# A change to a kernel

A Trainium2 kernel in raw Bass. Each change is traced through the code before it is run; then its result is given, and at the end why.

## The inputs

From the reference program:

~~~python
kernel_name = 'mk_cond_seq_d4_seqx_r4_68aaa9'
~~~

The reference program's inputs, by name, type and shape:

~~~text
x: float32 [16, 256, 256]
cond_256: float32 [16, 64]
fside_BxS_0: float32 [16, 256]
L0_cond_Wd: float32 [128, 256]
L0_cond_bd: float32 [128]
L0_cond_Wu: float32 [256, 128]
L0_cond_bu: float32 [256]
L0_cond_Wdd: float32 [32768, 64]
L0_cond_bdd: float32 [32768]
L0_cond_Wdu: float32 [32768, 64]
L0_cond_bdu: float32 [32768]
L1_cond_weight: float32 [256]
L1_cond_bias: float32 [256]
L1_cond_lin_w: float32 [256, 64]
L1_cond_lin_b: float32 [256]
L2_cond_W_t1: float32 [256, 64]
L2_cond_b_t1: float32 [256]
L2_cond_W_t2: float32 [256, 256]
L2_cond_b_t2: float32 [256]
L2_cond_W_c: float32 [1536, 256]
L2_cond_b_c: float32 [1536]
L2_cond_W_qkv: float32 [768, 256]
L2_cond_b_qkv: float32 [768]
L2_cond_W_o: float32 [256, 256]
L2_cond_b_o: float32 [256]
L2_cond_W_f1: float32 [1024, 256]
L2_cond_b_f1: float32 [1024]
L2_cond_W_f2: float32 [256, 1024]
L2_cond_b_f2: float32 [256]
L3_cond_norm_w: float32 [256, 64]
L3_cond_up_w: float32 [2048, 256]
L3_cond_down_w: float32 [256, 1024]
~~~

## The kernel

This version passes the check below. Parts that the changes do not touch are left out, as marked.

~~~python
from contextlib import ExitStack
import concourse.bass as bass
from concourse import mybir
F32 = mybir.dt.float32
F32R = mybir.dt.float32r
BF16 = mybir.dt.bfloat16
ALU = mybir.AluOpType
ACT = mybir.ActivationFunctionType
AX = mybir.AxisListType
P = 128
NB = 16
L = 256
D = 256
BN = 128
HC = 64
NH = 16
DH = D // NH
FF = 1024
RT = L // P
KT = D // P
FT = FF // P
NCH = 16
CHC = BN * D // NCH
QTS = 4
HALF = 512
DELTA = 0.1
EPS_LN = 1e-5
EPS_RMS = 1e-6
Q_MIN = 1e-5
ROUND = 1.5 * 2.0 ** 23
KQ = 3 * DH
KM = KQ + 2
PE_A = ["down", "up", "ht", "q", "k", "v"]
PE_S = [f"s{u}" for u in range(NH)]
PE_M = [f"m{g}" for g in range(4)]
# ... lines 36 to 46 stand in the diff
DVE_M = [f"{part}{g}" for g in range(4) for part in ("hi", "lo")]
DVE_O = ["rec0", "norm0", "rec1", "norm1"]
DVE_C = ["gate1", "st0", "st1", "ag0", "ag1", "n0", "n1", "gate2"]
DVE_D = ["h0", "h1", "amax0", "step0", "inv0", "back0", "ra0", "rb0",
         "h2", "h3", "amax1", "step1", "inv1", "back1", "ra1", "rb1", "y0", "y1"]
POOL_A = ["xbu", "ve0", "rs0", "w2", "x1", "xr", "ve1", "rs1", "lo"]
POOL_C = ["x2", "xr", "ve", "rs", "lo", "x3"]
POOL_D = ["ve", "rs", "lo"]
def at(steps, name, b):
    return b * len(steps) + (steps.index(name) + 1)
# ... lines 57 to 71 stand in the diff
    "POOL": """
        A.down A.up C.proj C.ln A.lna C.ht A.ln A.ht C.g3 C.xt""".split(),
  },
  "one": {
    "SP": """
        B.m0 A.load B.m1 B.m2 B.m3 A.k""".split(),
    "PE": """
        A.down A.up B.s0 B.s1 B.s2 B.s3 B.m0 B.s4 B.s5 B.s6 B.s7 A.ht B.m1 B.t0 B.s8 B.t1 B.s9 A.q B.t2 B.s10 B.o0 B.t3
        B.s11 B.o1 A.k B.t4 B.m2 B.t5 B.o2 B.s12 B.o3 A.v B.t6 B.o4 B.s13 B.t7 B.o5 B.s14 B.o6 B.o7 B.s15 B.t8 B.m3 B.t9
        B.t10 B.o8 B.t11 B.o9 B.t12 B.o10 B.t13 B.t14 B.o11 B.t15 B.o12 B.o13 B.o14 B.o15""".split(),
    "ACT": """
        A.down A.ht B.t0 B.t1 A.q B.t2 B.t3 B.t4 A.k B.t5 A.v B.t6 B.t7 B.t8 B.t9 B.t10 B.t11 B.t12 B.t13 B.t14 B.t15""".split(),
    "DVE": """
        A.up B.s0 B.s1 A.lna B.s2 B.s3 B.m0 A.ln B.s4 B.s5 A.lnb B.s6 B.s7 B.m1 B.s8 B.s9 B.s10 B.s11 B.m2 A.q B.s12 A.k
        B.s13 B.s14 A.cur B.s15 B.o7 B.m3 B.o15""".split(),
    "POOL": """
        A.down A.up A.lna A.ln A.ht""".split(),
  },
  "two": {
    "SP": """
        C.ot B.m0 A.load B.m1 B.m2 B.m3 A.k""".split(),
    "PE": """
        A.down C.ot A.up C.proj B.s0 B.s1 B.s2 B.s3 B.m0 C.ht B.s4 B.s5 C.f0 B.s6 B.s7 C.f1 C.f2 A.ht B.m1 B.s8 C.f3 B.t0
        B.s9 A.q B.t1 B.t2 B.s10 B.o0 B.t3 B.s11 A.k B.m2 B.t4 B.o1 B.o2 B.o3 B.t5 B.s12 A.v B.t6 B.s13 B.o4 C.g0 B.o5 B.t7
        B.o6 B.s14 B.o7 B.t8 B.s15 C.g1 B.t9 B.m3 B.t10 B.o8 B.o9 C.g2 B.t11 B.t12 B.o10 B.o11 B.t13 C.g3 B.o12 B.o13 B.t14
        B.t15 C.xt B.o14 B.o15""".split(),
    "ACT": """
        A.down C.ot C.ht C.f0 C.f1 A.ht C.f2 C.f3 B.t0 B.t1 B.t2 B.t3 A.q B.t4 A.k B.t5 B.t6 A.v B.t7 B.t8 B.t9 B.t10 B.t11
        B.t12 B.t13 B.t14 B.t15 C.xt""".split(),
    "DVE": """
        A.up C.proj B.s0 B.s1 B.s2 C.ln A.lna B.s3 C.lnb B.m0 A.ln B.s4 B.s5 A.lnb B.s6 B.s7 B.m1 B.s8 B.s9 B.s10 B.s11 B.m2
        A.q A.k B.s12 B.s13 B.s14 A.cur B.o7 B.s15 B.m3 C.g3 B.o15""".split(),
    "POOL": """
        A.down A.up C.proj C.ln A.lna A.ln C.ht A.ht C.g3 C.xt""".split(),
# ... lines 106 to 120 stand in the diff
    "POOL": """
        C.proj C.ln C.ht C.g3 C.xt""".split(),
  },
}
OWN_ORDER = {1: "one", 2: "two", NB: "drain"}
def order(slices, a, b, c, d):
    on = {"A": a, "B": b, "C": c, "D": d}
    out = []
    for name in slices:
        what = name[2:].rstrip("0123456789")
        if on[name[0]]:
            out.append((name[0], what, int(name[2 + len(what):] or 0)))
    return out
def cond_seq_kernel(nc, xT, x, hyper, base, cols, k64, rows, w_qkv, w_o, w_f1, w_f2, w_up, w_down, out,
                    rows_scratch, cur_scratch, qk_scratch):
    ctx = ExitStack()
    with ctx:
        def sb(name, shape, dt):
            return ctx.enter_context(nc.sbuf_tensor(name, shape, dt))
        def sem(name):
            return ctx.enter_context(nc.semaphore(name))
        wqkv_hi = sb("wqkv_hi", [P, KT, 3 * D], F32R)
        wqkv_lo_at = nc.sbuf_base
        wqkv_lo = sb("wqkv_lo", [P, KT, 3 * D], F32R)
        wf1_hi = sb("wf1_hi", [P, KT, FF], F32R)
        wf1_lo_at = nc.sbuf_base
        wf1_lo = sb("wf1_lo", [P, KT, FF], F32R)
# ... lines 148 to 151 left out
        wf2 = sb("wf2", [P, FT, D], F32)
        wq3 = sb("wq3", [P, FT, D], BF16)
# ... lines 154 to 157 left out
        identb = sb("identb", [P, P], BF16)
# ... lines 159 to 187 left out
        mvA = sb("mvA", [P, RT, 2], F32)
        rsA = sb("rsA", [P, 2, RT], F32)
        nmax = sb("nmax", [P, 2, 8], F32)
        m_hi = sb("m_hi", [8, 2, P], F32R)
        m_lo = sb("m_lo", [8, 2, P], F32R)
        Pr = sb("Pr", [P, 3, 2 * L], F32)
        rec = sb("rec", [P, RT, 8], F32)
        o_t = sb("o_t", [P, RT, D], F32)
        oT = sb("oT", [P, KT, L], F32)
        xc = sb("xc", [P, RT, D], F32)
        xcr = sb("xcr", [P, RT, D], F32)
        stC = sb("stC", [P, RT, 6], F32)
        mvC = sb("mvC", [P, RT, 2], F32)
        rsC = sb("rsC", [P, 2, RT], F32)
        hC = sb("hC", [P, KT, L], F32)
        hC_hi = sb("hC_hi", [P, KT, L], F32R)
        hC_lo = sb("hC_lo", [P, KT, L], F32R)
        G = sb("G", [P, FT, L], F32)
        x3 = sb("x3", [P, 2, RT, D], F32)
        hD = sb("hD", [P, KT, L], F32)
        hD_hi = sb("hD_hi", [P, KT, L], F32R)
        hD_lo = sb("hD_lo", [P, KT, L], F32R)
        sq = sb("sq", [P, D], F32)
        gl_at = nc.sbuf_base
        gl = sb("gl", [P, 2, HALF], F32)
        hd = sb("hd", [P, FF], F32)
        ssD = sb("ssD", [P, RT], F32)
# ... lines 215 to 221 stand in the diff
            t = nc.alloc_sbuf_tensor_at(name, shape, dt, offset=stage_at)
            stage_at += 4 * words
            return t
        hyp = staged("hyp", [P, 4, CHC], F32, 4 * CHC)
        gen = staged("gen", [2 * NB, 4, CHC], F32, 4 * CHC)
        wc = staged("wc", [P, KT, 6 * D], F32, KT * 6 * D)
        base_t = staged("base_t", [P, 2, 2, D], F32, 4 * D)
        condbd = staged("condbd", [P, 2 * NB], F32, 2 * NB)
        c64 = staged("c64", [HC, NB + 3 * D], F32, NB + 3 * D)
        wt2 = staged("wt2", [P, KT, D], F32, KT * D)
        side = staged("side", [P, KT, NB], F32, KT * NB)
        zb = staged("zb", [P, 4, KT, NB], F32, 4 * KT * NB)
        s1 = staged("s1", [P, KT, NB], F32, KT * NB)
        s2 = staged("s2", [P, KT, NB], F32, KT * NB)
        assert stage_at <= nc.sbuf_base, (stage_at, nc.sbuf_base)
        row_t = nc.alloc_sbuf_tensor_at("row_t", [NB, 8 * D], F32, offset=wup_lo_at)
        tb = nc.alloc_sbuf_tensor_at("tb", [NB, 8, D], F32, offset=wup_lo_at + 32 * D)
        wqkv_raw = nc.alloc_sbuf_tensor_at("wqkv_raw", [P, KT * 3 * D], F32, offset=wqkv_lo_at)
        wf1_raw = nc.alloc_sbuf_tensor_at("wf1_raw", [P, KT * FF], F32, offset=wf1_lo_at)
        wup_raw = nc.alloc_sbuf_tensor_at("wup_raw", [P, KT * 2 * FF], F32, offset=wup_lo_at)
        wdn_raw = nc.alloc_sbuf_tensor_at("wdn_raw", [P, FT * D], F32, offset=gl_at)
        bank = [ctx.enter_context(nc.psum_tensor(f"bank{i}", [P, HALF], F32)) for i in range(8)]
        F_BANK = [bank[5], bank[1], bank[2], bank[5]]
        S_BANK = [bank[3 * (u % 2)] if u < 8 else bank[0] for u in range(NH)]
        pe_a, pe_s, pe_m, pe_t, pe_o, pe_c, pe_d = (sem(f"pe_{s}") for s in "asmtocd")
        act_a, act_t, act_c, act_d = (sem(f"act_{s}") for s in "atcd")
        dve_a, dve_s, dve_m, dve_o, dve_c, dve_d = (sem(f"dve_{s}") for s in "asmocd")
        pool_a, pool_c, pool_d = (sem(f"pool_{s}") for s in "acd")
        xT_in, x_in, cur_in, tA_in, tC_in = (sem(f"{s}_in") for s in ("xT", "x", "cur", "tA", "tC"))
        qh_out, ql_out, kh_out, kl_out = (sem(f"{s}_out") for s in ("qh", "ql", "kh", "kl"))
# ... lines 252 to 257 stand in the diff
        small_in, k64_in, side_in, row_in, wt2_in, wc_in, cond_in, base_in = (
            sem(f"{s}_in") for s in ("small", "k64", "side", "row", "wt2", "wc", "cond", "base"))
        wqkv_in, wo_in, wf1_in, wup_in, wf2_in, wdn_in = (sem(f"{s}_in") for s in ("wqkv", "wo", "wf1", "wup", "wf2", "wdn"))
        act_w, dve_w, pe_w, prep, zero = sem("act_w"), sem("dve_w"), sem("pe_w"), sem("prep"), sem("zero")
        cur_ready = sem("cur_ready")
        pre_pe, pre_act, ones_set = sem("pre_pe"), sem("pre_act"), sem("ones_set")
        rows_out, cond_clear = sem("rows_out"), sem("cond_clear")
        block = ctx.enter_context(nc.Block())
        PREP = ["z1", "d1", "r1", "s1", "z2a", "z2", "d2", "r2", "s2", "mod", "scale3", "tbl", "a12", "co",
                "tb1", "tb2", "c", "a1co", "a2bf", "w2", "identb"]
        PRE_PE = ["t1", "t2", "mod", "s3", "tb", "a12", "co"]
        ACT_W = ["qkv", "f1", "up"]
        DVE_W = ["base", "qkv", "f1", "up", "wabs", "mean", "inv", "wround", "wclip", "wq"]
        def turns(eng, body, engine, before={}):
            full = ORDERS["full"][engine]
            def alone(t):
                slices = order(ORDERS[OWN_ORDER.get(t, "full")][engine], t < NB, 1 <= t <= NB, 2 <= t <= NB + 1, t >= 3)
                if (t, None) in before:
                    before[t, None]()
                first = 0
                for k, one in enumerate(slices):
                    if (t, one) in before:
                        body(t, t % 2, slices[first:k])
                        before[t, one]()
                        first = k
                body(t, t % 2, slices[first:])
            for t in range(4):
                alone(t)
# ... lines 286 to 290 left out
        def past(eng, sem_, steps, name, b, back):
            if not isinstance(b, int) or b >= back:
                eng.wait_ge(sem_, at(steps, name, b - back))
        @block.sync
        def _(sp):
# ... lines 296 to 322 left out
                    generated(i, s)
            sp.dma_start(base_t[:, :, :, :].rearrange("p a b c -> p (a b c)"), base).then_inc(base_in, 16)
            sp.wait_ge(prep, PREP.index("a2bf") + 1)
            sp.dma_start(rows_scratch, tb[:, 0:5, :]).then_inc(rows_out, 16)
            def load_rows(b):
                sp.dma_start(xT_t[:, :, :], xT[bass.ds(b, 1)].rearrange("o p a b -> (o p) a b")).then_inc(xT_in, 16)
                sp.dma_start(x_t[:, :, :], x[bass.ds(b, 1)].rearrange("o p a b -> (o p) a b")).then_inc(x_in, 16)
            def load_weights(b):
                sp.dma_start(cur[:, :].rearrange("p (s n) -> p s n", s=2),
                             cur_scratch[:, bass.ds(b, 1)].rearrange("s o p n -> (o p) s n")).then_inc(cur_in, 16)
                sp.dma_start(tA[:, :, :].rearrange("p a b -> p (a b)"),
                             rows_scratch[bass.ds(b, 1), 0:2, :].rearrange("o a b -> o (a b)").to_broadcast([P, 2 * D])).then_inc(tA_in, 16)
            load_rows(0)
            for s in range(4):
                generated(NCH // 4 - 1, s)
            sp.wait_ge(rows_out, 16)
            for s in range(4):
                sp.wait_ge(gen_out[s], 16 * (NCH // 4))
            load_weights(0)
            sp.dma_start(wqkv_raw[:, :], w_qkv).then_inc(wqkv_in, 16)
            sp.wait_ge(prep, len(PREP))
            sp.dma_start(wf1_raw[:, :], w_f1).then_inc(wf1_in, 16)
            sp.dma_start(wup_raw[:, :], w_up).then_inc(wup_in, 16)
            def late_weights():
                sp.dma_start(wf2[:, :, :].rearrange("p k n -> p (k n)"), w_f2).then_inc(wf2_in, 16)
                sp.dma_start(wdn_raw[:, :], w_down).then_inc(wdn_in, 16)
            def turn(t, par, slices):
                a, b, c = t, t - 1, t - 2
                index = lambda v: v if isinstance(v, int) else sp.snap(v)
                upcoming, gated, stored = index(t + 1), index(t - 2), index(t - 3)
                value = lambda v: v if isinstance(v, int) else sp.to_reg(v)
                xT_used, x_read, x_used = value(at(PE_A, "up", a)), value(at(POOL_A, "xr", a)), value(at(DVE_A, "x0", a))
                for stage, what, n in slices:
                    if (stage, what) == ("A", "k"):
                        for parts, ready_hi, ready_lo, outs, w in (
                                ((q_hi, q_lo), "qhi1", "qlo1", (qh_out, ql_out), 0),
                                ((k_hi, k_lo), "khi1", "klo1", (kh_out, kl_out), 2)):
                            sp.wait_ge(act_a, at(ACT_A, ready_hi, a))
                            sp.dma_start(qk_scratch[w], parts[0][:, :, :].rearrange("p a b -> p (a b)").bitcast(F32)).then_inc(outs[0], 16)
                            sp.wait_ge(dve_a, at(DVE_A, ready_lo, a))
                            sp.dma_start(qk_scratch[w + 1], parts[1][:, :, :].rearrange("p a b -> p (a b)").bitcast(F32)).then_inc(outs[1], 16)
                        for outs, dst, srcs, arrived in (((qh_out, ql_out), Qp, (0, 0, 1), qp_in), ((kh_out, kl_out), Kp, (2, 3, 2), kp_in)):
                            sp.wait_ge(outs[0], 16 * a + 16)
                            sp.wait_ge(outs[1], 16 * a + 16)
                            if not isinstance(a, int) or a >= 2:
                                sp.wait_ge(pe_t, at(PE_T, "t15", a - 2))
                            for half in range(2):
                                for r, w in enumerate(srcs):
                                    sp.dma_start(
                                        dst[64 * half + DH * r:64 * half + DH * (r + 1), par, :, :].rearrange("d (j c) n -> d j (c n)", j=4).bitcast(F32),
                                        qk_scratch[w, 64 * half:64 * half + 64, :].rearrange("(j d) n -> d j n", j=4)).then_inc(arrived, 16)
                    elif (stage, what) == ("B", "m"):
                        sp.wait_ge(dve_m, at(DVE_M, f"lo{n}", b))
                        for half in range(2):
                            for row, part in ((KQ, m_hi), (KQ + 1, m_lo)):
                                src = part[4 * half:4 * half + 4, n % 2, :]
                                sp.dma_start(Qp[64 * half + row:64 * half + row + 1, 1 - par, 2 * n:2 * n + 2, :].bitcast(F32),
                                             src.bitcast(F32)).then_inc(mx_in[n], 16)
                    elif (stage, what) == ("A", "load"):
                        if not isinstance(t, int) or t + 1 < NB:
                            sp.wait_ge(pe_a, xT_used)
                            sp.wait_ge(pool_a, x_read)
                            sp.wait_ge(dve_a, x_used)
                            load_weights(upcoming)
                            load_rows(upcoming)
                    elif (stage, what) == ("C", "ot"):
                        past(sp, dve_c, DVE_C, "gate2", c, 1)
# ... lines 390 to 395 stand in the diff
            turns(sp, turn, "SP", {(1, None): late_weights})
            for r in range(RT):
                sp.wait_ge(y_out[r], 16 * NB)
        @block.tensor
        def _(pe):
            def three(dst, lhs, rhs, first, last):
                for i, (l, r) in enumerate(((lhs[0], rhs[0]), (lhs[1], rhs[0]), (lhs[0], rhs[1]))):
                    mm = pe.matmul(dst, l, r, start=first and i == 0, stop=last and i == 2)
                return mm
            def generate(i, s):
                pe.wait_ge(hyp_in[s], i * 16 + 16)
                for q in range(QTS):
                    if not isinstance(i, int) or i or s:
                        pe.wait_ge(gen_act if q % 2 == 0 else gen_dve, i * 8 + (2 * s + q // 2 - 1))
                    pe.matmul(bank[q][0:2 * NB, :], condbd[:, :], hyp[:, s, q * HALF:(q + 1) * HALF], start=True, stop=True).then_inc(hyp_mm, 1)
            pe.wait_ge(k64_in, 16)
            for m in range(KT):
                mm = pe.matmul(bank[4][:, m * NB:(m + 1) * NB], c64[:, NB + m * P:NB + (m + 1) * P], c64[:, 0:NB], start=True, stop=True)
            mm.then_inc(pre_pe, 1)
            pe.wait_ge(cond_in, 32)
            generate(0, 0)
            pe.wait_ge(wt2_in, 16)
            pe.wait_ge(prep, PREP.index("s1") + 1)
            for m in range(KT):
                for k in range(KT):
                    mm = pe.matmul(bank[5][:, m * NB:(m + 1) * NB], wt2[:, k, m * P:(m + 1) * P], s1[:, k, :], start=k == 0, stop=k == KT - 1)
            mm.then_inc(pre_pe, 1)
            generate(0, 1)
            pe.wait_ge(wc_in, 16)
            pe.wait_ge(prep, PREP.index("s2") + 1)
# ... lines 426 to 439 left out
            pe.wait_ge(prep, PREP.index("mod") + 1)
# ... lines 441 to 447 left out
            pe.wait_ge(prep, len(PREP))
            def with_qkv():
                pe.wait_ge(dve_w, at(DVE_W, "qkv", 0))
            def with_f1():
                pe.wait_ge(dve_w, at(DVE_W, "f1", 0))
# ... lines 453 to 458 left out
            def turn(t, par, slices):
                a, b, c, d = t, t - 1, t - 2, t - 3
                with_c = any(s[0] == "C" for s in slices)
# ... lines 462 to 550 left out
                def c_ot():
                    pe.wait_ge(dve_o, at(DVE_O, "norm1", c))
                    past(pe, dve_c, DVE_C, "gate2", c, 1)
                    if isinstance(c, int) and c == 0:
# ... lines 555 to 559 left out
                def c_proj():
                    pe.wait_ge(act_c, at(ACT_C, "ot", c))
# ... lines 562 to 571 left out
                def c_f(n):
                    if n == 0:
                        pe.wait_ge(pool_c, at(POOL_C, "lo", c))
                    if n == 3:
                        pe.wait_ge(act_c, at(ACT_C, "gelu1", c))
# ... lines 577 to 579 left out
                                       (hC_hi[:, k, :], hC_lo[:, k, :]), k == 0, k == KT - 1)
                    mm.then_inc(pe_c, 1)
                def c_g(n):
                    r = n // 2
                    if n == 0:
                        pe.wait_ge(act_c, at(ACT_C, "gelu7", c))
                        if not isinstance(a, int) or a < NB:
                            pe.wait_ge(dve_a, at(DVE_A, "klo1", a))
                    for k in range(4 * (n % 2), 4 * (n % 2) + 4):
                        mm = pe.matmul(bank[5][:, r * D:(r + 1) * D], G[:, k, r * P:(r + 1) * P], wf2[:, k, :], start=k == 0, stop=k == FT - 1)
                    if n == 3:
                        mm.then_inc(pe_c, 1)
                def c_xt():
                    pe.wait_ge(pool_c, at(POOL_C, "x3", c))
                    past(pe, dve_d, DVE_D, "y1", c, 1)
                    for k in range(KT):
                        for r in range(RT):
                            mm = pe.transpose(bank[6][:, k * L + r * P:k * L + (r + 1) * P], x3[:, par, r, k * P:(k + 1) * P], ident)
                    mm.then_inc(pe_d, 1)
                def d_u(n):
                    r, col = n // 2, (n % 2) * HALF
                    if n == 0:
                        pe.wait_ge(pool_d, at(POOL_D, "lo", d))
                    else:
                        pe.wait_ge(act_d, at(ACT_D, f"gelu{n - 1}", d))
                    lhs = [(hD_hi[:, k, r * P:(r + 1) * P], hD_lo[:, k, r * P:(r + 1) * P]) for k in range(KT)]
                    for k in range(KT):
                        c0 = FF + col
# ... lines 608 to 632 stand in the diff
                        {"down": a_down, "up": a_up, "ht": a_ht, "q": a_q, "k": a_k, "v": a_v}[what]()
                    elif stage == "B":
                        {"s": b_s, "m": b_m, "t": b_t, "o": b_o}[what](n)
                    elif stage == "C" and what in ("ot", "proj", "ht", "xt"):
# ... lines 637 to 644 stand in the diff
            def generated(i, s):
                if not isinstance(i, int):
                    act.wait_ge(gen_out[s], i * 16)
                for q in (0, 2):
                    act.wait_ge(hyp_mm, i * (4 * QTS) + (QTS * s + q + 1))
                    act.activation(gen[:, s, q * HALF:(q + 1) * HALF], bank[q][0:2 * NB, :], ACT.Copy).then_inc(gen_act, 1)
            act.wait_ge(prep, PREP.index("z1") + 1)
            act.activation(zb[:, 1], zb[:, 0], ACT.Exp, scale=-1.0).then_inc(pre_act, 1)
            generated(0, 0)
            act.wait_ge(prep, PREP.index("z2") + 1)
            act.activation(zb[:, 3], zb[:, 2], ACT.Exp, scale=-1.0).then_inc(pre_act, 1)
            generated(0, 1)
            generated(0, 2)
            act.wait_ge(prep, PREP.index("tbl") + 1)
            act.activation(tb[:, 6, :], tb[:, 5, :], ACT.Tanh).then_inc(pre_act, 1)
            generated(0, 3)
            def high_part(hi, raw, arrived):
                act.wait_ge(arrived, 16)
                act.activation(hi[:, :, :].rearrange("p k n -> p (k n)"), raw[:, :], ACT.Copy).then_inc(act_w, 1)
            with act.Fori(1, NCH // 4) as i:
                for s in range(4):
                    generated(i, s)
            act.wait_ge(rows_out, 16)
            act.wait_ge(prep, len(PREP))
            for s in range(4):
                act.wait_ge(gen_out[s], 16 * (NCH // 4))
            def qkv_weights():
# ... lines 672 to 675 left out
            def turn(t, par, slices):
# ... lines 677 to 685 left out
                def a_ht():
                    act.wait_ge(pe_a, at(PE_A, "ht", a))
                    past(act, pool_a, POOL_A, "lo", a, 1)
                    modulate(hA, bank[4], 0, a, act_a)
                    act.wait_ge(act_a, at(ACT_A, "ev1", a))
                    past(act, pe_a, PE_A, "v", a, 1)
                    act.activation(hA_hi[:, :, :], hA[:, :, :], ACT.Copy).then_inc(act_a, 1)
                def a_parts(what, src, dst, bias, outs):
                    act.wait_ge(pe_a, at(PE_A, what, a))
                    if not isinstance(a, int) or a >= 1:
# ... lines 696 to 698 left out
                def a_v():
                    act.wait_ge(pe_a, at(PE_A, "v", a))
                    past(act, pe_o, PE_O, "o15", a, 2)
                    act.activation(Va[:, par, :, :, 0:DH], bank[4][:, :].rearrange("p (r h e) -> p r h e", r=RT, h=NH),
                                   ACT.Copy).then_inc(act_a, 1)
                def b_t(h):
# ... lines 705 to 707 left out
                    else:
                        past(act, pe_o, PE_O, "o15", b, 1)
                    act.activation(Pr[:, h % 3, :], bank[1 + h % 2][:, :], ACT.Exp, scale=DH ** -0.5).then_inc(act_t, 1)
                def c_ot():
                    act.wait_ge(pe_c, at(PE_C, "ot", c))
                    past(act, pe_c, PE_C, "proj", c, 1)
                    act.activation(oT[:, :, :].rearrange("p k n -> p (k n)"), bank[5][:, :], ACT.Copy).then_inc(act_c, 1)
                def c_ht():
                    act.wait_ge(pe_c, at(PE_C, "ht", c))
                    past(act, pool_c, POOL_C, "lo", c, 1)
                    modulate(hC, bank[5], 4, c, act_c)
                    act.wait_ge(act_c, at(ACT_C, "ev1", c))
                    past(act, pe_c, PE_C, "f3", c, 1)
                    act.activation(hC_hi[:, :, :], hC[:, :, :], ACT.Copy).then_inc(act_c, 1)
                def c_f(n):
                    act.wait_ge(pe_c, at(PE_C, f"f{n}", c))
                    past(act, pe_c, PE_C, "y", c, 1)
                    for m in (2 * n, 2 * n + 1):
                        act.activation(G[:, m, :], F_BANK[n][:, (m % 2) * L:(m % 2 + 1) * L], ACT.Gelu_apprx_tanh,
                                       bias=bf1[:, m:m + 1]).then_inc(act_c, 1)
                def c_xt():
                    act.wait_ge(pool_c, at(POOL_C, "x3", c))
                    for r in range(RT):
                        if r:
                            act.wait_ge(act_d, at(ACT_D, "sq0", c))
                        else:
                            past(act, pool_d, POOL_D, "ve", c, 1)
                            past(act, act_d, ACT_D, "sq1", c, 1)
                        act.activation(sq[:, :], x3[:, par, r, :], ACT.Square, scale=D ** -0.5, accum_out=ssD[:, r:r + 1]).then_inc(act_d, 1)
                    act.wait_ge(pe_d, at(PE_D, "xt", c))
                    past(act, pool_d, POOL_D, "lo", c, 1)
                    for k in range(KT):
                        act.activation(hD[:, k, :], bank[6][:, k * L:(k + 1) * L], ACT.Copy, scale=scale3[:, k, bass.ds(c, 1)]).then_inc(act_d, 1)
                    act.wait_ge(act_d, at(ACT_D, "ev1", c))
                    past(act, pe_d, PE_D, "v3", c, 1)
                    act.activation(hD_hi[:, :, :], hD[:, :, :], ACT.Copy).then_inc(act_d, 1)
                def d_u(n):
                    act.wait_ge(pe_d, at(PE_D, f"g{n}", d))
                    if n == 0:
                        act.wait_ge(pool_d, at(POOL_D, "rs", d))
                    if n >= 2:
                        act.wait_ge(dve_d, at(DVE_D, f"h{n - 2}", d))
# ... lines 750 to 762 stand in the diff
                            a_down()
                        elif what == "ht":
                            a_ht()
                        elif what == "q":
                            a_parts("q", bank[4], q_hi, bq, qh_out)
                        elif what == "k":
                            a_parts("k", bank[5], k_hi, bk, kh_out)
                        elif what == "v":
                            a_v()
                    elif stage == "B" and what == "t":
                        b_t(n)
                    elif stage == "C":
                        if what == "ot":
                            c_ot()
                        elif what == "ht":
                            c_ht()
                        elif what == "f":
                            c_f(n)
                        elif what == "xt":
                            c_xt()
# ... lines 783 to 790 stand in the diff
            def bcast(col, n):
                return col.unsqueeze(2).to_broadcast([P, col.shape[1], n])
            def z(i):
                return zb[:, i]
            done = [0]
            def step(ins):
                ins.then_inc(prep, 1)
                done[0] += 1
            def after_last():
                dve.wait_ge(prep, done[0])
            def generated(i, s):
                if not isinstance(i, int):
                    dve.wait_ge(gen_out[s], i * 16)
                for q in (1, 3):
                    dve.wait_ge(hyp_mm, i * (4 * QTS) + (QTS * s + q + 1))
                    dve.tensor_copy(gen[:, s, q * HALF:(q + 1) * HALF], bank[q][0:2 * NB, :]).then_inc(gen_dve, 1)
            mm4 = bank[4][:, 0:KT * NB].rearrange("p (k n) -> p k n", k=KT)
            mm5 = bank[5][:, 0:KT * NB].rearrange("p (k n) -> p k n", k=KT)
            dve.wait_ge(small_in, 16)
            dve.wait_ge(pre_pe, 1)
            step(dve.tensor_tensor(z(0), mm4, bcast(bt1, NB), ALU.add))
            dve.wait_ge(pre_act, 1)
            step(dve.tensor_scalar(z(1), z(1), 1.0, None, ALU.add))
            after_last()
            step(dve.reciprocal(z(1), z(1)))
            after_last()
            step(dve.tensor_tensor(s1[:, :, :], z(0), z(1), ALU.mult))
            generated(0, 0)
# ... lines 819 to 853 left out
            step(dve.tensor_copy(identb[:, :], ident))
            assert done[0] == len(PREP)
# ... lines 856 to 858 left out
            def low_part(hi, lo, raw, step_):
                dve.wait_ge(act_w, at(ACT_W, step_, 0))
                dve.tensor_tensor(lo[:, :, :].rearrange("p k n -> p (k n)"), raw[:, :],
                                  hi[:, :, :].rearrange("p k n -> p (k n)").bitcast(F32), ALU.subtract).then_inc(dve_w, 1)
# ... lines 863 to 865 left out
            dve.wait_ge(prep, len(PREP))
# ... lines 867 to 877 left out
            def late_weights():
                low_part(wf1_hi, wf1_lo, wf1_raw, "f1")
# ... lines 880 to 882 left out
            def ternary():
# ... lines 884 to 892 left out
                dve.tensor_scalar(wq3[:, :, :].rearrange("p k n -> p (k n)"), dwn, -1.0, None, ALU.max).then_inc(dve_w, 1)
            def turn(t, par, slices):
                a, b, c, d = t, t - 1, t - 2, t - 3
                def stats(src, st, mv, sem_, steps, names, batch):
                    values = [at(steps, names[r], batch) for r in range(RT)]
                    values = [v if isinstance(v, int) else dve.to_reg(v) for v in values]
                    for r in range(RT):
                        dve.bn_stats(st[:, r, :], src[:, r, :]).then_inc(sem_, 1)
                    for r in range(RT):
                        dve.wait_ge(prep, len(PREP))
# ... lines 903 to 908 left out
                def a_up():
                    dve.wait_ge(pe_a, at(PE_A, "up", a))
                    dve.wait_ge(pool_a, at(POOL_A, "xbu", a))
                    past(dve, pe_a, PE_A, "ht", a, 1)
# ... lines 913 to 926 left out
                def a_parts(what, src, hi, lo, bias, outs):
                    dve.wait_ge(act_a, at(ACT_A, f"{what}hi1", a))
                    if not isinstance(a, int) or a >= 1:
                        dve.wait_ge(outs, 16 * a)
                    for m in range(2):
                        dve.scalar_tensor_tensor(lo[:, m, :], src[:, m * L:(m + 1) * L], bias[:, m:m + 1], hi[:, m, :].bitcast(F32),
# ... lines 933 to 943 left out
                def b_m(g):
# ... lines 945 to 947 left out
                    elif not isinstance(b, int) or b >= 1:
                        dve.wait_ge(mx_in[g + 2], 64 * b)
                    dve.tensor_copy(m_hi[:, g % 2, :], bank[0][0:8, 0:P]).then_inc(dve_m, 1)
                    dve.wait_ge(dve_m, at(DVE_M, f"hi{g}", b))
                    dve.tensor_tensor(m_lo[:, g % 2, :], bank[0][0:8, 0:P], m_hi[:, g % 2, :].bitcast(F32), ALU.subtract).then_inc(dve_m, 1)
                def b_o(h):
# ... lines 954 to 959 left out
                    else:
                        past(dve, dve_o, DVE_O, "norm1", b, 1)
                        past(dve, pe_c, PE_C, "ot", b, 1)
# ... lines 963 to 970 left out
                def c_proj():
                    dve.wait_ge(pe_c, at(PE_C, "proj", c))
                    dve.wait_ge(tC_in, 16 * c + 16)
                    past(dve, pe_c, PE_C, "ht", c, 1)
# ... lines 975 to 982 left out
                    dve.wait_ge(pool_c, at(POOL_C, "xr", c))
                    normalise(xc, mvC, rsC, dve_c)
                def c_g(n):
                    if n != 3:
                        return
                    dve.wait_ge(pe_c, at(PE_C, "y", c))
                    past(dve, dve_d, DVE_D, "y1", c, 2)
                    dve.tensor_tensor(x3[:, par, :, :], bank[5][:, :].rearrange("p (r n) -> p r n", r=RT), over_rows(tC[:, 1, :]),
                                      ALU.mult).then_inc(dve_c, 1)
                def d_u(n):
                    dve.wait_ge(pe_d, at(PE_D, f"v{n}", d))
                    dve.wait_ge(act_d, at(ACT_D, f"gelu{n}", d))
                    if n == 2:
                        dve.wait_ge(dve_d, at(DVE_D, "rb0", d))
                    elif n == 0:
                        past(dve, dve_d, DVE_D, "rb1", d, 1)
                    dve.scalar_tensor_tensor(hd[:, (n % 2) * HALF:(n % 2 + 1) * HALF], bank[7][:, :], rsD[:, 1, n // 2:n // 2 + 1],
                                             gl[:, n % 2, :], ALU.mult, ALU.mult).then_inc(dve_d, 1)
                def d_quant(r):
                    top, size, inv, back = (am[:, r, i:i + 1] for i in range(4))
                    dve.wait_ge(dve_d, at(DVE_D, f"h{2 * r + 1}", d))
                    dve.tensor_reduce(top, hd[:, :], AX.X, ALU.max, apply_absolute_value=True).then_inc(dve_d, 1)
                    dve.wait_ge(dve_d, at(DVE_D, f"amax{r}", d))
                    dve.tensor_scalar(size, top, Q_MIN, 1.0 / 127.0, ALU.max, ALU.mult).then_inc(dve_d, 1)
                    dve.wait_ge(dve_d, at(DVE_D, f"step{r}", d))
                    dve.reciprocal(inv, size).then_inc(dve_d, 1)
                    dve.tensor_tensor(back, size, wmean[:, 0:1], ALU.mult).then_inc(dve_d, 1)
# ... lines 1010 to 1016 stand in the diff
                    dve.wait_ge(dve_d, at(DVE_D, f"back{r}", d))
                    if not isinstance(d, int) or d >= 1:
                        dve.wait_ge(y_out[r], 16 * d)
                    dve.scalar_tensor_tensor(ys[:, r, :], bank[6][:, 0:D], am[:, r, 3:4], x3[:, 1 - par, r, :], ALU.mult, ALU.add).then_inc(dve_d, 1)
                for stage, what, n in slices:
                    if stage == "A":
                        if what == "up":
                            a_up()
                        elif what == "lna":
                            a_n0()
                        elif what == "ln":
                            a_ln()
                        elif what == "lnb":
                            a_n1()
                        elif what == "cur":
                            if not isinstance(t, int) or t + 1 < NB:
                                combine(t + 1)
                        elif what == "q":
                            a_parts("q", bank[4], q_hi, q_lo, bq, ql_out)
                        elif what == "k":
                            a_parts("k", bank[5], k_hi, k_lo, bk, kl_out)
                    elif stage == "B":
                        if what == "s":
                            b_s(n)
                        elif what == "m":
                            b_m(n)
                        elif what == "o":
                            b_o(n)
                    elif stage == "C":
# ... lines 1046 to 1053 left out
                    else:
                        if what == "u":
                            d_u(n)
                        elif what == "quant":
                            d_quant(n)
                        elif what == "y":
                            d_y(n)
            turns(dve, turn, "DVE", {(0, ("A", "ln", 0)): qkv_weights, (1, ("B", "o", 15)): late_weights, (2, ("B", "o", 15)): ternary})
        @block.gpsimd
        def _(pool):
# ... lines 1064 to 1073 left out
            pool.wait_ge(prep, len(PREP))
# ... lines 1075 to 1078 left out
            def turn(t, par, slices):
# ... lines 1080 to 1105 left out
                def low_part(lo, full, hi, sem_):
                    pool.tensor_tensor(lo[:, :, :], full[:, :, :], hi[:, :, :].bitcast(F32), ALU.subtract).then_inc(sem_, 1)
                def a_ht():
                    pool.wait_ge(act_a, at(ACT_A, "hi", a))
                    past(pool, pe_a, PE_A, "v", a, 1)
                    low_part(hA_lo, hA, hA_hi, pool_a)
                def c_ht():
                    pool.wait_ge(act_c, at(ACT_C, "hi", c))
                    past(pool, pe_c, PE_C, "f3", c, 1)
# ... lines 1115 to 1130 left out
                def c_xt():
                    pool.wait_ge(act_d, at(ACT_D, "sq1", c))
                    past(pool, act_d, ACT_D, "gelu3", c, 1)
                    past(pool, dve_d, DVE_D, "h3", c, 1)
                    rstd(ssD[:, :], rsD, eps_rms, pool_d, POOL_D, "ve", c)
                    pool.wait_ge(act_d, at(ACT_D, "hi", c))
                    past(pool, pe_d, PE_D, "v3", c, 1)
                    low_part(hD_lo, hD, hD_hi, pool_d)
                for stage, what, n in slices:
                    if stage == "A":
# ... lines 1141 to 1148 left out
                        elif what == "ht":
                            a_ht()
                    elif stage == "C":
# ... lines 1152 to 1155 left out
                        elif what == "ht":
# ... lines 1157 to 1159 left out
                        elif what == "xt":
# ... lines 1161 to 1214 left out
~~~

## The check

Each version is built for the chip and then run in the instruction-level simulator with its race detector on. The run must end, and the outputs must be finite and agree with the reference within bounds. A version can fail by a data race, a semaphore race, a deadlock, NaN or inf, wrong values, a read of memory that it has not written, or a refusal by the build. The simulator fills memory that was never written with NaN and refuses most reads of bytes that still belong to an earlier tile.

## Change 1, to the kernel above

~~~diff
--- before.py
+++ after.py
@@ -36,11 +36,11 @@
 PE_T = [f"t{h}" for h in range(NH)]
 PE_O = [f"o{h}" for h in range(NH)]
 PE_C = ["ot", "proj", "ht", "f0", "f1", "f2", "f3", "y"]
-PE_D = ["xt", "g0", "v0", "g1", "v1", "g2", "v2", "g3", "v3", "qt0", "y0", "qt1", "y1"]
+PE_D = ["xt", "g0", "v0", "g1", "v1", "g2", "v2", "g3", "v3", "y0", "y1"]
 ACT_A = ["relu", "ev0", "ev1", "hi", "qhi0", "qhi1", "khi0", "khi1", "v"]
 ACT_T = [f"exp{h}" for h in range(NH)]
 ACT_C = ["ot", "ev0", "ev1", "hi"] + [f"gelu{m}" for m in range(FT)]
-ACT_D = ["sq0", "sq1", "ev0", "ev1", "hi", "gelu0", "gelu1", "gelu2", "gelu3", "qt0", "qt1"]
+ACT_D = ["sq0", "sq1", "ev0", "ev1", "hi", "gelu0", "gelu1", "gelu2", "gelu3"]
 DVE_A = ["x0", "st0", "st1", "ag0", "ag1", "n0", "n1", "st2", "st3", "ag2", "ag3", "n2", "n3",
          "qlo0", "qlo1", "klo0", "klo1"]
 DVE_S = [f"max{u}" for u in range(NH)]
@@ -57,15 +57,15 @@
 ORDERS = {
   "full": {
     "SP": """
-        C.ot B.m0 A.load B.m1 B.m2 B.m3 A.k D.y0 D.y1""".split(),
+        C.ot B.m0 A.load D.qt0 B.m1 B.m2 B.m3 A.k D.qt1 D.y0 D.y1""".split(),
     "PE": """
         A.down B.s0 C.ot B.s1 A.up C.proj D.u0 B.s2 B.s3 D.u1 B.m0 C.ht B.s4 B.s5 D.u2 B.s6 B.s7 C.f0 C.f1 C.f2 A.ht B.m1
         C.f3 B.t0 B.s8 B.t1 D.u3 B.s9 A.q B.s10 B.o0 B.t2 B.s11 B.t3 B.o1 A.k B.t4 B.o2 B.m2 B.t5 B.o3 B.t6 B.s12 A.v B.o4
-        B.o5 B.s13 B.t7 C.g0 B.s14 B.o6 B.t8 B.s15 B.t9 B.o7 B.m3 C.g1 D.qt0 B.t10 C.g2 B.o8 D.y0 D.qt1 B.o9 B.o10 B.t11
-        B.t12 C.g3 B.t13 B.t14 B.o11 B.t15 B.o12 D.y1 B.o13 C.xt B.o14 B.o15""".split(),
+        B.o5 B.s13 B.t7 C.g0 B.s14 B.o6 B.t8 B.s15 B.t9 B.o7 B.m3 C.g1 B.t10 C.g2 B.o8 D.y0 B.o9 B.o10 B.t11 B.t12 C.g3
+        B.t13 B.t14 B.o11 B.t15 B.o12 D.y1 B.o13 C.xt B.o14 B.o15""".split(),
     "ACT": """
         A.down C.ot D.u0 D.u1 C.ht D.u2 C.f0 C.f1 C.f2 A.ht B.t0 B.t1 C.f3 B.t2 B.t3 A.q B.t4 A.k B.t5 B.t6 D.u3 B.t7 B.t8
-        B.t9 B.t10 D.qt0 B.t11 B.t12 A.v B.t13 D.qt1 B.t14 B.t15 C.xt""".split(),
+        B.t9 B.t10 B.t11 B.t12 A.v B.t13 B.t14 B.t15 C.xt""".split(),
     "DVE": """
         B.s0 A.up C.proj B.s1 A.lna C.ln D.u0 B.s2 B.s3 C.lnb B.m0 D.u1 A.ln B.s4 B.s5 D.quant0 B.s6 A.lnb B.s7 B.m1 D.u2
         B.s8 B.s9 B.s10 B.s11 A.q B.m2 A.k B.s12 D.u3 B.s13 B.s14 B.s15 B.o7 B.m3 D.quant1 D.y0 C.g3 D.y1 A.cur B.o15""".split(),
@@ -106,15 +106,15 @@
   },
   "drain": {
     "SP": """
-        C.ot B.m0 B.m1 B.m2 B.m3 D.y0 D.y1""".split(),
+        C.ot B.m0 D.qt0 B.m1 B.m2 B.m3 D.qt1 D.y0 D.y1""".split(),
     "PE": """
         C.ot B.s0 C.proj B.s1 B.s2 D.u0 B.s3 D.u1 B.m0 B.s4 C.ht B.s5 D.u2 B.s6 B.s7 C.f0 C.f1 C.f2 C.f3 B.m1 B.t0 B.s8 D.u3
         B.s9 B.t1 B.o0 B.t2 B.s10 B.t3 B.o1 B.s11 B.m2 B.o2 B.t4 B.o3 B.t5 B.t6 B.s12 B.o4 B.s13 B.o5 B.t7 C.g0 B.s14 B.o6
-        B.o7 B.s15 D.qt0 C.g1 B.t8 B.t9 B.m3 B.o8 B.t10 C.g2 D.y0 B.o9 B.t11 D.qt1 B.t12 B.o10 B.t13 B.o11 C.g3 B.o12 B.t14
-        B.t15 B.o13 D.y1 B.o14 B.o15 C.xt""".split(),
+        B.o7 B.s15 C.g1 B.t8 B.t9 B.m3 B.o8 B.t10 C.g2 D.y0 B.o9 B.t11 B.t12 B.o10 B.t13 B.o11 C.g3 B.o12 B.t14 B.t15 B.o13
+        D.y1 B.o14 B.o15 C.xt""".split(),
     "ACT": """
-        C.ot D.u0 D.u1 C.ht D.u2 C.f0 C.f1 C.f2 C.f3 B.t0 B.t1 B.t2 B.t3 B.t4 B.t5 D.u3 B.t6 B.t7 D.qt0 B.t8 B.t9 B.t10
-        B.t11 D.qt1 B.t12 B.t13 B.t14 B.t15 C.xt""".split(),
+        C.ot D.u0 D.u1 C.ht D.u2 C.f0 C.f1 C.f2 C.f3 B.t0 B.t1 B.t2 B.t3 B.t4 B.t5 D.u3 B.t6 B.t7 B.t8 B.t9 B.t10 B.t11
+        B.t12 B.t13 B.t14 B.t15 C.xt""".split(),
     "DVE": """
         B.s0 C.proj B.s1 C.ln D.u0 C.lnb B.s2 B.s3 B.m0 B.s4 D.u1 B.s5 B.s6 D.quant0 B.s7 B.m1 D.u2 B.s8 B.s9 B.s10 B.s11
         B.m2 B.s12 B.s13 B.s14 D.u3 B.s15 B.o7 B.m3 D.quant1 D.y0 C.g3 D.y1 B.o15""".split(),
@@ -215,7 +215,7 @@
         rsD = sb("rsD", [P, 2, RT], F32)
         am = sb("am", [P, RT, 4], F32)
         qi = sb("qi", [P, RT, FF], BF16)
-        qT = sb("qT", [P, FT, P], BF16)
+        qT = sb("qT", [P, RT, FT, P], BF16)
         ys = sb("ys", [P, RT, D], F32)
         def staged(name, shape, dt, words):
             nonlocal stage_at
@@ -252,6 +252,7 @@
         qp_in, kp_in = sem("qp_in"), sem("kp_in")
         mx_in = [sem(f"mx_in{g}") for g in range(4)]
         y_out = [sem(f"y_out{r}") for r in range(RT)]
+        qt_in = [sem(f"qt_in{r}") for r in range(RT)]
         hyp_in = [sem(f"hyp_in{i}") for i in range(4)]
         gen_out = [sem(f"gen_out{i}") for i in range(4)]
         hyp_mm, gen_act, gen_dve = sem("hyp_mm"), sem("gen_act"), sem("gen_dve")
@@ -390,6 +391,10 @@
                         past(sp, pool_c, POOL_C, "xr", c, 1)
                         sp.dma_start(tC[:, :, :].rearrange("p a b -> p (a b)"),
                                      rows_scratch[bass.ds(gated, 1), 2:5, :].rearrange("o a b -> o (a b)").to_broadcast([P, 3 * D])).then_inc(tC_in, 16)
+                    elif (stage, what) == ("D", "qt"):
+                        sp.wait_ge(dve_d, at(DVE_D, f"rb{n}", t - 3))
+                        past(sp, pe_d, PE_D, f"y{n}", t - 3, 1)
+                        sp.dma_start_transpose(qT[:, n, :, :], qi[:, n, :]).then_inc(qt_in[n], 16)
                     elif (stage, what) == ("D", "y"):
                         sp.wait_ge(dve_d, at(DVE_D, f"y{n}", t - 3))
                         sp.dma_start(out[bass.ds(stored, 1), n * P:(n + 1) * P, :].rearrange("o p n -> (o p) n"), ys[:, n, :]).then_inc(y_out[n], 16)
@@ -608,25 +613,18 @@
                         mm = three(bank[6][:, :], lhs[k], (wup_hi[:, k, c0:c0 + HALF], wup_lo[:, k, c0:c0 + HALF]), k == 0, k == KT - 1)
                     mm.then_inc(pe_d, 1)
                     if n == 0:
-                        past(pe, act_d, ACT_D, "qt1", d, 1)
+                        past(pe, dve_d, DVE_D, "h3", d, 1)
                     else:
                         pe.wait_ge(dve_d, at(DVE_D, f"h{n - 1}", d))
                     for k in range(KT):
                         mm = three(bank[7][:, :], lhs[k], (wup_hi[:, k, col:col + HALF], wup_lo[:, k, col:col + HALF]), k == 0, k == KT - 1)
                     mm.then_inc(pe_d, 1)
-                def d_qt(r):
-                    pe.wait_ge(dve_d, at(DVE_D, "h3" if r == 0 else "rb1", d))
-                    if r == 1:
-                        pe.wait_ge(act_d, at(ACT_D, "qt0", d))
-                    for k in range(FT):
-                        mm = pe.transpose(bank[7][:, :].bitcast(BF16)[:, k * P:(k + 1) * P], qi[:, r, k * P:(k + 1) * P], identb[:, :])
-                    mm.then_inc(pe_d, 1)
                 def d_y(r):
-                    pe.wait_ge(act_d, at(ACT_D, f"qt{r}", d))
+                    pe.wait_ge(qt_in[r], 16 * d + 16)
                     if r == 1:
                         pe.wait_ge(dve_d, at(DVE_D, "y0", d))
                     for k in range(FT):
-                        mm = pe.matmul(bank[6][:, 0:D], qT[:, k, :], wq3[:, k, :], start=k == 0, stop=k == FT - 1)
+                        mm = pe.matmul(bank[6][:, 0:D], qT[:, r, k, :], wq3[:, k, :], start=k == 0, stop=k == FT - 1)
                     mm.then_inc(pe_d, 1)
                 for stage, what, n in slices:
                     if stage == "A" and what in ("down", "up", "ht", "q", "k", "v"):
@@ -637,8 +635,8 @@
                         {"ot": c_ot, "proj": c_proj, "ht": c_ht, "xt": c_xt}[what]()
                     elif stage == "C" and what in ("f", "g"):
                         {"f": c_f, "g": c_g}[what](n)
-                    elif stage == "D" and what in ("u", "qt", "y"):
-                        {"u": d_u, "qt": d_qt, "y": d_y}[what](n)
+                    elif stage == "D" and what in ("u", "y"):
+                        {"u": d_u, "y": d_y}[what](n)
             turns(pe, turn, "PE", {(0, ("A", "q", 0)): with_qkv, (2, None): with_f1, (3, None): with_up})
         @block.scalar
         def _(act):
@@ -750,13 +748,6 @@
                     else:
                         past(act, dve_d, DVE_D, f"h{n + 2}", d, 1)
                     act.activation(gl[:, n % 2, :], bank[6][:, :], ACT.Gelu, scale=rsD[:, 1, n // 2:n // 2 + 1]).then_inc(act_d, 1)
-                def d_qt(r):
-                    act.wait_ge(pe_d, at(PE_D, f"qt{r}", d))
-                    if r:
-                        act.wait_ge(pe_d, at(PE_D, "y0", d))
-                    else:
-                        past(act, pe_d, PE_D, "y1", d, 1)
-                    act.activation(qT[:, :, :].rearrange("p k n -> p (k n)"), bank[7][:, :].bitcast(BF16), ACT.Copy).then_inc(act_d, 1)
                 for stage, what, n in slices:
                     if stage == "A":
                         if what == "down":
@@ -783,8 +774,6 @@
                     elif stage == "D":
                         if what == "u":
                             d_u(n)
-                        elif what == "qt":
-                            d_qt(n)
             turns(act, turn, "ACT", {(0, ("A", "ht", 0)): qkv_weights, (1, None): late_weights})
         @block.vector
         def _(dve):
@@ -1010,7 +999,8 @@
                     dve.wait_ge(dve_d, at(DVE_D, f"inv{r}", d))
                     dve.tensor_scalar(hd[:, :], hd[:, :], inv, ROUND, ALU.mult, ALU.add).then_inc(dve_d, 1)
                     dve.wait_ge(dve_d, at(DVE_D, f"ra{r}", d))
-                    past(dve, pe_d, PE_D, f"qt{r}", d, 1)
+                    if not isinstance(d, int) or d >= 1:
+                        dve.wait_ge(qt_in[r], 16 * d)
                     dve.tensor_scalar(qi[:, r, :], hd[:, :], -ROUND, 127.0, ALU.add, ALU.min).then_inc(dve_d, 1)
                 def d_y(r):
                     dve.wait_ge(pe_d, at(PE_D, f"y{r}", d))
~~~

### Trace

1. Hunks in order.
 - `PE_D`, `ACT_D` lose `qt0`, `qt1`; lengths go 13 to 11 and 11 to 9.
 - `ORDERS` "full" and "drain": SP gains `D.qt0`, `D.qt1`; PE and ACT lose them.
 - `qT` becomes `[P, RT, FT, P]` BF16, 2048 B more per partition.
 - New semaphores `qt_in[0..1]`.
 - SP: new branch `("D", "qt")`, a transposing DMA from `qi[:, n, :]` to `qT[:, n, :, :]`.
 - PE `d_u(0)`: the wait before bank 7 becomes `h3` of the previous batch. `d_qt` goes. `d_y` waits on `qt_in[r]` and reads `qT[:, r, k, :]`.
 - PE dispatch drops `qt`. ACT `d_qt` and its dispatch go.
 - DVE `d_quant`: the wait before rewriting `qi` becomes `qt_in[r]` at `16 * d`.

2. Counts. Every wait on `pe_d` and `act_d` uses `at(steps, name, b)`, so shorter lists must match shorter increments. PE per batch: xt 1, four g and four v, y0, y1, giving 11. ACT per batch: sq 2, ev 2, hi 1, gelu 4, giving 9. Both match. No printed line still names `qt0` or `qt1` in those lists.

3. Is the DMA operand legal? Source is `[128, 1024]` BF16 in SBUF, destination `[128, 8, 128]` BF16 in SBUF, issued from SP. The Trainium skill's DMA page requires HWDGE, a 2-byte dtype, SBUF destination and partitions a multiple of 16; these hold. For block k the matmul needs `qT[p, r, k, m] = qi[m, r, k*128+p]`, the natural blocked transpose. The skill does not give the builder's index order for a 3-D output, so a small doubt remains. The same page warns of two transposing streams corrupting each other: both transposes come from SP and no other transposing DMA is printed, so there is one stream. The 2 KiB growth is small and the full total cannot be formed.

4. `qi` and `qT` handshakes. d=0: DVE writes `qi[:, 0]` with no `qt_in` wait and increments `rb0`; SP waits `rb0`, transposes, and `qt_in[0]` reaches 16; PE waits 16. d=1: DVE waits 16 before rewriting `qi[:, 0]`, SP waits `rb0` of d=1 and `y0` of d=0 before rewriting `qT[:, 0]`, and PE waits 32. d=15: DVE waits 240, PE waits 256. Each `qt_in[r]` has only one DMA in flight, because the next is behind DVE's wait for the full count of the previous. No mixed increments arise.

5. Could the new SP position lock? SP issues `D.qt0` after `A.load` and before `B.m1`; its `rb0` needs `h1`, hence `v1` and `gelu1`. PE reaches `D.u1` before `B.m0`, and DVE places `D.quant0` before `B.m1`. `D.qt1` sits after `A.k`; `rb1` needs `D.quant1` on DVE, after `B.m3`, which needs PE `B.m3`. PE's `D.y1` is after that. SP's later `D.y0` needs DVE `y0`, itself after `quant1`. No cycle appears in the printed lines.

6. Bank 7 reuse. `v0` of batch d now waits `past(pe, dve_d, DVE_D, "h3", d, 1)`. `h3` is the last printed reader of bank 7 in batch d-1, since the removed transposes were the later users. Later writes in the batch wait `h{n-1}`. This closes.

7. Bank 6 reuse at `d_y(0)`. The removed PE `d_qt(0)` carried a wait on `h3`, and DVE's `d_u(3)` waits `act_d` for `gelu3`; the removed wait on ACT `qt0` also lay after `gelu3`. So y0's overwrite of `bank[6][:, 0:D]` was behind ACT's read `act.activation(gl[:, n % 2, :], bank[6][:, :], ACT.Gelu, ...)` for n=3. Does the new wait keep that? `qt_in[0]` at `16*d + 16` follows `rb0`, which follows `ra0`, `inv0`, `amax0` and `h1`. `D.quant0` precedes `D.u2` and `D.u3` on DVE, so the chain reaches `gelu1` and not `gelu3`.

8. Does another PE wait cover it? In `d_u(3)` PE waits `gelu2` before g3 and `h2` before v3; neither covers `gelu3`. In a turn with B slices, "full" ACT has `D.u3 B.t7 B.t8` and PE runs `B.t9 B.o7 ... B.o8 D.y0`. The PE bodies of t and o are left out, but Pr and the alternating banks suggest waits for exp7 and exp8, and the ACT queue is strict FIFO, so those turns may be covered. In "drain", ACT has `D.u3 B.t6 B.t7` and PE reaches `B.o8` before `D.y0`, likewise.

9. The tail turns. `turns` calls `order(..., t < NB, 1 <= t <= NB, 2 <= t <= NB + 1, t >= 3)`. The D stage of batch 15 has t=18, using "full" because `OWN_ORDER` has only 1, 2 and 16; the line driving the tail is left out, but SP's closing `y_out` wait of `16 * NB` requires that batch. At t=18 only D slices survive: PE runs u0, u1, u2, u3, y0, y1; ACT runs u0 to u3; DVE runs u0, u1, quant0, u2, u3, quant1, y0, y1; SP runs qt0, qt1, y0, y1.

10. t=18, d=15. PE writes g3 into bank 6 (512 columns) and increments; ACT may start `gelu3` reading them. PE does v3 in bank 7 after `h2`, then y0 waits `qt_in[0]` for 256. That transpose was released before `h2`, so it can be complete already. Then y0 writes bank 6 columns 0 to 255 with `start=True`. No semaphore links `gelu3`'s finish to it. At t=17, PE has `C.g0 C.g1 C.g2` between `D.u3` and `D.y0`; `c_g(0)` waits C's `gelu7`, which ACT issues in `C.f3` before `D.u3`, so it does not cover either.

11. Can timing hide it? v3 is six matmuls, perhaps longer than one gelu, so values might survive a given run. The order is still absent; the PSUM page of the Trainium skill calls for guarding by bank and quadrant, and TensorE write against ScalarE read of one bank is exactly its collision pair.

12. Remaining places. y1 still waits DVE `y0` before overwriting bank 6; `C.xt` waits `y1` of the previous batch; `x3` and `hd` waits are untouched.

13. Weighing: transpose index order is a minor doubt; the lost `gelu3` to y0 ordering on bank 6 is present in the tail turns on every schedule. The forecast is a data race on PSUM bank 6 between ACT's `gelu3` and PE's y0.

Verdict before the run: it fails with a data race (chance of passing: 12 in 100).

### Result

The version failed with a data race.

~~~text
PsumBankConflict: PSUM bank conflict (core 0): PE WRITE(bank6) and the earlier Activation READ(bank6) both use PSUM bank 6, partitions 0-31, and nothing orders them: the earlier instruction is Activation instruction #765 and engine PE is only synchronized with Activation instructions through #764.
Prior Instruction I-5986 : ACT Activation wait:S[dve_d]>=254 out=[dt.float32@gl_set+512:[[1024, 128], [1, 512]]] in=[dt.float32@bank6_set:[[512, 128], [1, 512]], 0, dt.float32@rsD_set+3:[[4, 128], [1, 1]], 0] func=ActivationFunctionType.Gelu  update:S[act_d]++1
Current Instruction I-4493 :  PE Matmult wait:S[qt_in0]>=240 out=[dt.float32@bank6_set:[[512, 128], [1, 256]]] in=[dt.bfloat16@wq3_set:[[2048, 128], [1, 256]], dt.bfloat16@qT_set:[[2048, 128], [1, 128]]] start_tensor_calc=True stop_tensor_calc=False tile_size=(128, 128) tile_position=(0, 0) 
~~~

## Trying a fix

Steps 7 and 10 found this fault. Activation #765 is `gelu3` reading bank6: its `dve_d>=254` is `h1` at d=14. The PE write waits `qt_in0>=240`, so it is y0 of that batch at t=17. The trace wrote out t=18, one turn later.

~~~diff
--- before.py
+++ after.py
@@ -622,4 +622,6 @@
                 def d_y(r):
                     pe.wait_ge(qt_in[r], 16 * d + 16)
+                    if r == 0:
+                        pe.wait_ge(act_d, at(ACT_D, "gelu3", d))
                     if r == 1:
                         pe.wait_ge(dve_d, at(DVE_D, "y0", d))
~~~

PE's y0 now starts after the last ACT read of bank 6, in every turn; y1 follows it in queue order. `gelu3` waits on `g3` and `h1`, both earlier than y0, and the slices ahead of `D.u3` in the ACT queue have their PE work before `D.y0` too, so no cycle arises. The count is 9 * d + 9, matching nine increments per batch. The remaining risk is the transposed index order, which the race may have hidden. A pass is likely. Chance of passing: 85 in 100.

The patched version passed the check.

The patched version passed in the simulator and was not run on a chip. The wait cures the fault; it gives up only the overlap of `gelu3` with `y0`, which was the race, and keeps the transposing DMA. "after the last ACT read of bank 6, in every turn" holds for batch d alone: ACT's `c_xt` reads `bank[6]` again later in turns with `C.xt`. The printed lines show no other place to mend.

## Why change 1 failed

Two engines that use one PSUM bank and quadrant must be ordered. The checker's message states it, and so does the Trainium skill's PSUM page, which measures a TensorE write against a ScalarE read as an error with wrong data. A chip whose accesses overlap is harmed; how often they overlap here was not measured. Before the change, PE's waits on DVE `h3` and ACT `qt0`, both after `gelu3`, protected `y0`.

The trace in hindsight. The forecast of the trace was right. Step 7 decided it by following `qt_in[0]` back to `h1` and `gelu1`. Step 10 worked d=15 at t=18; the checker stopped one turn earlier, which the same step had also found open.

Step 8 rested on the left-out `t` and `o` bodies; the report at t=17 agrees with it for the earlier turns but does not prove it. Step 9 rested on the left-out tail of `turns`; the message confirms t=17, not t=18. Step 3's doubt about the transpose order is settled for the simulator by the patched version, which keeps the same `dma_start_transpose` operands and passes.

To carry over. When a step is removed or replaced, list what its removed waits also ordered, in other PSUM banks and in any other memory, and check the turns where neighbouring stages are absent.
